# A change to a kernel

A Trainium2 kernel in Tile for eight cores. Each change is traced through the code before it is run; then its result is given, and at the end why.

## The inputs

From the reference program:

~~~python
kernel_name = 'mk_prb_d2_jaxref_r8_97765e'
~~~

The reference program's inputs, by name, type and shape, before any split over the cores:

~~~text
L0_attn_x: bfloat16 [4, 1024, 128]
L0_attn_wq: bfloat16 [128, 128]
L0_attn_aq: bfloat16 [16, 128]
L0_attn_bq: bfloat16 [128, 16]
L0_attn_wk: bfloat16 [128, 128]
L0_attn_ak: bfloat16 [16, 128]
L0_attn_bk: bfloat16 [128, 16]
L0_attn_wv: bfloat16 [128, 128]
L0_attn_av: bfloat16 [16, 128]
L0_attn_bv: bfloat16 [128, 16]
L0_attn_wo: bfloat16 [128, 128]
L0_attn_ao: bfloat16 [16, 128]
L0_attn_bo: bfloat16 [128, 16]
L0_ffn_Wr: bfloat16 [128, 8]
L0_ffn_W1: bfloat16 [8, 128, 512]
L0_ffn_W2: bfloat16 [8, 512, 128]
L0_ffn_W3: bfloat16 [8, 128, 512]
L1_attn_W: bfloat16 [768, 128]
L1_attn_b: bfloat16 [768]
L1_attn_Wd: bfloat16 [128, 256]
L1_ffn_gate_w: bfloat16 [128, 8]
L1_ffn_gate_b: bfloat16 [8]
L1_ffn_w1: bfloat16 [8, 128, 512]
L1_ffn_b1: bfloat16 [8, 512]
L1_ffn_w2: bfloat16 [8, 512, 128]
L1_ffn_b2: bfloat16 [8, 128]
~~~

## The kernel

This version passes the check below.

~~~python
import concourse.bass as bass
from concourse import mybir
from concourse.masks import make_identity
AF = mybir.ActivationFunctionType
ALU = mybir.AluOpType
BF = mybir.dt.bfloat16
F32 = mybir.dt.float32
U32 = mybir.dt.uint32
AX = mybir.AxisListType
ET = mybir.EngineType
GROUPS = [
    [(0, 0, 512)],
    [(1, 0, 448), (7, 448, 64)],
    [(2, 0, 384), (6, 384, 128)],
    [(3, 0, 320), (5, 320, 192)],
    [(4, 0, 256)],
]
def input_shard_spec():
    return {"L0_attn_x": (("core_a", "core_b"), None, None)}
def kernel(tc, ins, outs):
    nc = tc.nc
    V, S, G, T = nc.vector, nc.scalar, nc.gpsimd, nc.tensor
    with tc.sbuf_pool(name="cst", bufs=1) as cst, tc.sbuf_pool(name="wk", bufs=2) as wk:
        _body(tc, nc, V, S, G, T, cst, wk, ins, outs)
def _body(tc, nc, V, S, G, T, cst, wk, ins, outs):
    ins = {k: v[tuple(slice(None) for _ in v.shape)] for k, v in ins.items()}
    def sb(name, shape, dt=F32):
        return cst.tile(list(shape), dt, name=name)
    ld = nc.sync.dma_start
    x_all = sb("x_all", [128, 8, 128], BF)
    w4 = sb("w4", [128, 4, 128], BF)
    a4 = sb("a4", [16, 4, 128], BF)
    b4 = sb("b4", [128, 4, 16], BF)
    wr_b = sb("wr_b", [128, 2, 8], BF)
    W1 = sb("W1", [128, 8, 512], BF)
    W3 = sb("W3", [128, 8, 512], BF)
    W2 = sb("W2", [128, 8, 4, 128], BF)
    U1 = sb("U1", [128, 8, 512], BF)
    U2 = sb("U2", [128, 8, 4, 128], BF)
    x_src = ins["L0_attn_x"].rearrange("b (m h q c) d -> (b h) m q (c d)", h=2, q=16, c=4)
    for h in range(2):
        [nc.scalar, nc.sync][h].dma_start(out=x_all[:, 4 * h:4 * h + 4, :].rearrange("p c d -> p (c d)"), in_=x_src[h])
    def ld_w(i):
        n = "kqvo"[i]
        ld(out=w4[:, i, :], in_=ins["L0_attn_w" + n])
        ld(out=b4[:, i, :], in_=ins["L0_attn_b" + n])
        ld(out=a4[:, i, :], in_=ins["L0_attn_a" + n])
    def ld_w13(e, n):
        ld(out=W1[:, e:e + n], in_=ins["L0_ffn_W1"][e:e + n].rearrange("e d f -> d e f"))
        ld(out=W3[:, e:e + n], in_=ins["L0_ffn_W3"][e:e + n].rearrange("e d f -> d e f"))
    ld_w(0)
    ld_w(1)
    ld_w(2)
    ld(out=wr_b[:, 0, :], in_=ins["L0_ffn_Wr"])
    ld_w13(0, 2)
    ld_w(3)
    ld(out=W2[:, 0:4], in_=ins["L0_ffn_W2"][0:4].rearrange("e (p b) d -> p e b d", b=4))
    ld_w13(2, 2)
    ld(out=wr_b[:, 1, :], in_=ins["L1_ffn_gate_w"])
    wg = sb("wg", [128, 6, 128], BF)
    ld(out=wg[:], in_=ins["L1_attn_W"].rearrange("(k p) d -> p k d", p=128))
    wd = sb("wd", [128, 256], BF)
    ld(out=wd[:], in_=ins["L1_attn_Wd"])
    gb_b = sb("gb_b", [1, 8], BF)
    ld(out=gb_b[:], in_=ins["L1_ffn_gate_b"].unsqueeze(0))
    b2_b = sb("b2_b", [8, 128], BF)
    ld(out=b2_b[:], in_=ins["L1_ffn_b2"])
    bg_b = sb("bg_b", [128, 6], BF)
    ld(out=bg_b[:], in_=ins["L1_attn_b"].rearrange("(k p) -> p k", p=128))
    b1_b = sb("b1_b", [128, 8, 4], BF)
    ld(out=b1_b[:], in_=ins["L1_ffn_b1"].rearrange("e (p b) -> p e b", b=4))
    ld_w13(4, 4)
    ld(out=W2[:, 4:8], in_=ins["L0_ffn_W2"][4:8].rearrange("e (p b) d -> p e b d", b=4))
    for e in range(0, 8, 4):
        ld(out=U1[:, e:e + 4], in_=ins["L1_ffn_w1"][e:e + 4].rearrange("e d f -> d e f"))
        ld(out=U2[:, e:e + 4], in_=ins["L1_ffn_w2"][e:e + 4].rearrange("e (p b) d -> p e b d", b=4))
    vaug = sb("vaug", [128, 8, 4, 4, 32], BF)
    id_f = sb("id_f", [128, 128])
    make_identity(nc, id_f[:])
    id_b = sb("id_b", [128, 128], BF)
    G.tensor_copy(id_b[:], id_f[:])
    msk2 = sb("msk2", [128, 2, 64], BF)
    G.memset(msk2[:], 1.0)
    G.affine_select(out=msk2[:], in_=msk2[:], pattern=[[64, 2], [1, 64]], compare_op=ALU.is_ge, fill=0.0, base=0, channel_multiplier=-1)
    iota8 = sb("iota8", [128, 8])
    G.iota(iota8[:], pattern=[[1, 8]], base=0, channel_multiplier=0, allow_small_or_imprecise_dtypes=True)
    ones1 = sb("ones1", [1, 128])
    G.memset(ones1[:], 1.0)
    perm = sb("perm", [128, 2, 128], BF)
    kmask = sb("kmask", [128, 4])
    msk = sb("msk", [128, 1, 64], BF)
    C = sb("C", [128, 2, 17])
    def ln_rs(mv, rs):
        V.tensor_scalar(out=rs, in0=mv, scalar1=1e-5, scalar2=None, op0=ALU.add)
        S.activation(rs, rs, AF.Ln)
        S.activation(rs, rs, AF.Exp, scale=-0.5)
    def ln_apply(eng, out, x, m, r):
        eng.tensor_scalar(out=out, in0=x, scalar1=m, scalar2=r, op0=ALU.subtract, op1=ALU.mult)
    def router(lg, x32, wr, name, bias=None, eps=False, use_tanh=False, mm=True):
        for c in range(4) if mm else ():
            T.matmul(lg[:, c, :], lhsT=x32[:, c, :], rhs=wr, start=True, stop=bias is None)
            if bias is not None:
                T.matmul(lg[:, c, :], lhsT=ones1[:], rhs=bias, start=False, stop=True)
        l = sb(name + "l", [128, 4, 8])
        V.tensor_copy(l[:], lg[:])
        mx = sb(name + "mx", [128, 4, 8])
        ix = sb(name + "ix", [128, 4, 8], U32)
        for c in range(4):
            V.max(out=mx[:, c, :], in_=l[:, c, :])
        ex = sb(name + "ex", [128, 4, 8])
        V.tensor_tensor(out=ex[:], in0=mx[:], in1=mx[:, :, 0:1].broadcast_to([128, 4, 8]), op=ALU.subtract)
        for c in range(4):
            V.max_index(out=ix[:, c, :], in_max=mx[:, c, :], in_values=l[:, c, :])
        ixf = sb(name + "ixf", [128, 4, 2])
        V.tensor_copy(ixf[:], ix[:, :, 0:2])
        cb = sb(name + "cb", [128, 4, 8])
        cb2 = sb(name + "cb2", [128, 4, 8])
        io = iota8[:].unsqueeze(1).broadcast_to([128, 4, 8])
        for k, t in ((0, cb), (1, cb2)):
            V.tensor_tensor(out=t[:], in0=io, in1=ixf[:, :, k:k + 1].broadcast_to([128, 4, 8]), op=ALU.is_equal)
        yield
        if use_tanh:
            S.activation(ex[:], ex[:], AF.Tanh, scale=0.5)
        else:
            S.activation(ex[:], ex[:], AF.Exp)
        yield
        if use_tanh:
            om = sb(name + "om", [128, 4, 8])
            V.tensor_scalar(out=om[:], in0=ex[:], scalar1=-1.0, scalar2=1.0, op0=ALU.mult, op1=ALU.add)
            V.reciprocal(om[:], om[:])
            V.scalar_tensor_tensor(out=ex[:], in0=ex[:], scalar=1.0, in1=om[:], op0=ALU.add, op1=ALU.mult)
        den = sb(name + "den", [128, 4, 1])
        V.tensor_tensor(out=den[:], in0=ex[:, :, 0:1], in1=ex[:, :, 1:2], op=ALU.add)
        if eps:
            sm = sb(name + "sm", [128, 4, 1])
            V.reduce_sum(out=sm[:], in_=ex[:], axis=AX.X)
            V.scalar_tensor_tensor(out=den[:], in0=sm[:], scalar=1e-9, in1=den[:], op0=ALU.mult, op1=ALU.add)
        V.reciprocal(den[:], den[:])
        w = sb(name + "w", [128, 4, 2])
        V.tensor_tensor(out=w[:], in0=ex[:, :, 0:2], in1=den[:].broadcast_to([128, 4, 2]), op=ALU.mult)
        for k, t in ((0, cb), (1, cb2)):
            V.tensor_tensor(out=t[:], in0=t[:], in1=w[:, :, k:k + 1].broadcast_to([128, 4, 8]), op=ALU.mult)
        V.tensor_tensor(out=cb[:], in0=cb[:], in1=cb2[:], op=ALU.add)
        yield cb
    cbd = nc.dram_tensor("cbd", [8, 512], F32)
    with tc.manual_schedule(engines={ET.Activation, ET.PE, ET.DVE, ET.Pool}):
        pid_v = V.partition_id()
        h_v = pid_v % 2
        h_t = T.partition_id() % 2
        V.reduce_sum(out=kmask[:], in_=id_f[:].rearrange("p (i j d) -> p j i d", j=4, d=8), axis=AX.XY)
        V.tensor_copy(msk[:], msk2[:, bass.ds(h_v, 1), :])
        for j in range(4):
            o = 16 * (j % 2) + 8
            G.memset(vaug[:, :, j, :, o:o + 8], 1.0)
        G.memset(perm[:], 0.0)
        for k in range(2):
            G.tensor_copy(perm[:, k, :].rearrange("p (i jj r) -> p i jj r", jj=2, r=16)[:, :, :, 0:8], id_b[:].rearrange("p (i k jj d) -> p k i jj d", k=2, jj=2, d=8)[:, k])
        S.preload_act_table_set("natural_log_exp_and_others")
        with tc.psum_pool(name="ps", bufs=1) as ps:
            def bank(name, shape=(128, 512), dt=F32):
                return ps.tile(list(shape), dt, name=name, tag="hg", bufs=3)
            def bank2(name, shape=(128, 2, 512), dt=F32):
                return ps.tile(list(shape), dt, name=name, tag="sc", bufs=2)
            def bankc(name, shape=(128, 512), dt=F32):
                return ps.tile(list(shape), dt, name=name, tag="cy")
            wm = bankc("wm")
            def warm(n):
                for _ in range(n):
                    T.matmul(wm[:, 0:128], lhsT=id_b[:], rhs=id_b[:], start=True, stop=True)
            bT = sb("bT", [16, 4, 128], BF)
            WT = sb("WT", [128, 4, 128], BF)
            fold_t = []
            def fold_a(lo, hi, ev):
                bt = bank("bt", (16, 4, 128), BF)
                fold_t.append(bt)
                for i in range(lo, hi):
                    T.transpose(bt[:, i, :], b4[:, i, :], id_b[:])
                ev(bT[:, lo:hi], bt[:, lo:hi])
            def fold_b(lo, hi, ev):
                wt = bank("wt", (128, 4, 128))
                for i in range(lo, hi):
                    T.matmul(wt[:, i, :], lhsT=w4[:, i, :], rhs=id_b[:], start=True, stop=False)
                    T.matmul(wt[:, i, :], lhsT=a4[:, i, :], rhs=bT[:, i, :], start=False, stop=True)
                ev(WT[:, lo:hi], wt[:, lo:hi])
            def s_16th(o, i):
                S.activation(o, i, AF.Copy, scale=1.0 / 16)
            def v_16th(o, i):
                V.tensor_scalar(out=o, in0=i, scalar1=1.0 / 16, scalar2=None, op0=ALU.mult)
            st = sb("st", [128, 8, 6])
            mva = sb("mva", [128, 8, 2])
            rsa = sb("rsa", [128, 8, 1])
            nmr = sb("nmr", [128, 8, 1])
            xna = sb("xna", [128, 8, 128], BF)
            xaT = sb("xaT", [128, 2, 512], BF)
            pta = [bank2("pta%d" % h, (128, 4, 128), BF) for h in range(2)]
            warm(16)
            fold_a(0, 3, lambda o, i: None)
            for h in range(2):
                lo, hi = 4 * h, 4 * h + 4
                for c in range(lo, hi):
                    V.bn_stats(out=st[:, c, :], in_=x_all[:, c, :])
                for c in range(lo, hi):
                    V.bn_aggr(out=mva[:, c, :], in_=st[:, c, :])
                ln_rs(mva[:, lo:hi, 1:2], rsa[:, lo:hi])
            V.scalar_tensor_tensor(out=nmr[:, 0:2], in0=mva[:, 0:2, 0:1], scalar=-1.0, in1=rsa[:, 0:2], op0=ALU.mult, op1=ALU.mult)
            for c in range(2):
                S.activation(xna[:, c, :], x_all[:, c, :], AF.Identity, bias=nmr[:, c, :], scale=rsa[:, c, :])
            s_16th(bT[:, 0:3], fold_t[0][:, 0:3])
            warm(6)
            fold_b(0, 3, S.copy)
            S.preload_act_table_set("exp_and_others")
            for c in range(2, 8):
                ln_apply(V, xna[:, c, :], x_all[:, c, :], mva[:, c, 0:1], rsa[:, c, :])
            for h in range(2):
                for c in range(4):
                    T.transpose(pta[h][:, c, :], xna[:, 4 * h + c, :], id_b[:])
                V.tensor_copy(xaT[:, h, :].rearrange("d (p c) -> d c p", c=4), pta[h][:])
                warm(4)
            xo16 = sb("xo16", [128, 512], BF)
            KT = sb("KT", [128, 1024], BF)
            KTm = sb("KTm", [128, 4, 1024], BF)
            def kview(t, h):
                return t.rearrange("d (m h r) -> d m h r", h=2, r=64)[:, :, h, :]
            pks = []
            for h in range(2):
                pk = bank("pk")
                T.matmul(pk[:], lhsT=WT[:, 0, :], rhs=xaT[:, h, :], start=True, stop=True)
                pks.append(pk[:].rearrange("d (m r) -> d m r", r=64))
            pq = bank("pq")
            T.matmul(pq[:].unsqueeze(1), lhsT=WT[:, 1, :], rhs=xaT[:, bass.ds(h_t, 1), :], start=True, stop=True)
            QT = sb("QT", [128, 512], BF)
            V.tensor_scalar(out=kview(KTm[:, 0, :], 0), in0=pks[0], scalar1=kmask[:, 0:1], scalar2=None, op0=ALU.mult)
            S.activation(kview(KTm[:, 0, :], 1), pks[1], AF.Copy, scale=kmask[:, 0:1])
            V.tensor_copy(QT[:], pq[:])
            V.tensor_copy(kview(KT[:], 0), pks[0])
            V.tensor_copy(kview(KT[:], 1), pks[1])
            for j in range(4):
                o = 16 * (1 - j % 2)
                V.memset(vaug[:, :, j, :, o:o + 16], 0.0)
            V.tensor_copy(xo16[:].unsqueeze(1), xaT[:, bass.ds(h_v, 1), :])
            xoc16 = sb("xoc16", [128, 4, 128], BF)
            xoc = xoc16[:].rearrange("d c p -> d (c p)")
            warm(6)
            steps = [(j, gi, i2) for j in range(4) for gi in range(5) for i2 in range(2)]
            NS = len(steps)
            sct, Pt, cur = {}, {}, {}
            def score(s):
                j, gi, i2 = steps[s]
                sc = bank2("scr")
                for kb, off, n in GROUPS[gi]:
                    for k in range(2):
                        i = 2 * i2 + k
                        T.matmul(sc[:, k, off:off + n], lhsT=KTm[32 * i:32 * i + 32, j, 128 * kb:128 * kb + 128], rhs=QT[32 * i:32 * i + 32, 512 - n:512], start=True, stop=True)
                sct[s] = sc
            def expo(s):
                j, gi, i2 = steps[s]
                if i2 == 0:
                    Pt[(j, gi)] = wk.tile([128, 4, 512], BF, name="P", tag="P", bufs=7)
                P = Pt[(j, gi)]
                wid = GROUPS[gi][-1][1] + GROUPS[gi][-1][2]
                S.activation(P[:, 2 * i2:2 * i2 + 2, 0:wid], sct.pop(s)[:, :, 0:wid], AF.Exp, bias=-25.0, scale=1.0 / 8.0 ** 0.5)
                if i2 == 1:
                    eng = V if s == NS - 1 else G
                    for kb, off, n in GROUPS[gi]:
                        eng.tensor_tensor(out=P[:, :, off:off + 64], in0=P[:, :, off:off + 64], in1=msk[:].broadcast_to([128, 4, 64]), op=ALU.mult)
            cds = []
            def pv_group(q):
                j, gi = divmod(q, 5)
                P = Pt.pop((j, gi))
                first, last = (j % 2 == 0 and gi == 0), (j % 2 == 1 and gi == 4)
                if first:
                    cur["ctx"] = bankc("ctx")
                ctx = cur["ctx"]
                for kb, off, n in GROUPS[gi]:
                    for i in range(4):
                        T.matmul(ctx[32 * i:32 * i + 32, 512 - n:512], lhsT=vaug[:, kb, j, i, :], rhs=P[:, i, off:off + n], start=first, stop=last, skip_group_check=True)
                if last:
                    cd = sb("cd%d" % (j // 2), [128, 512])
                    V.tensor_copy(cd[:], ctx[:])
                    cds.append(cd)
            hts, acs, xcs = {}, {}, {}
            def xc(e):
                cB = wk.tile([128, 512], F32, name="cB", tag="cB", bufs=3)
                nc.sync.dma_start(out=cB[:], in_=cbd[e:e + 1, :].partition_broadcast(128).rearrange("p o l -> p (o l)"))
                xcs[e] = sb("xc%d" % e, [128, 512], BF)
                G.tensor_tensor(out=xcs[e][:], in0=xo32[:].rearrange("d c p -> d (c p)"), in1=cB[:], op=ALU.mult)
            def ffn_ph(b):
                e, f = divmod(b, 4)
                ph = bank("ph")
                T.matmul(ph[:], lhsT=W1[:, e, f::4], rhs=xoc, start=True, stop=True)
                t = wk.tile([128, 512], F32, name="t", tag="f32", bufs=4)
                S.activation(t[:], ph[:], AF.Tanh, scale=0.5)
                u = wk.tile([128, 512], F32, name="u", tag="uu", bufs=7)
                V.scalar_tensor_tensor(out=u[:], in0=t[:], scalar=1.0, in1=ph[:], op0=ALU.add, op1=ALU.mult)
                hts[b] = u
            def ffn_pg(b):
                e, f = divmod(b, 4)
                pg = bank("pg")
                T.matmul(pg[:], lhsT=W3[:, e, f::4], rhs=xcs[e][:], start=True, stop=True)
                ac = wk.tile([128, 512], BF, name="ac", tag="ac", bufs=18)
                V.tensor_tensor(out=ac[:], in0=hts.pop(b)[:], in1=pg[:], op=ALU.mult)
                acs[b] = ac
            def ffn_y(b, y, first, last):
                e, f = divmod(b, 4)
                ac = acs.pop(b)
                for c in range(4):
                    T.matmul(y[:, c, :], lhsT=ac[:, 128 * c:128 * c + 128], rhs=W2[:, e, f, :], start=first and c == 0, stop=last and c == 3, skip_group_check=True)
            x_own = sb("x_own", [128, 4, 128], BF)
            mvo = sb("mvo", [128, 4, 1])
            rso = sb("rso", [128, 4, 1])
            xn = sb("xn", [128, 4, 128])
            xo32 = sb("xo32", [128, 4, 128])
            wr = sb("wr", [128, 2, 8])
            WgT = sb("WgT", [128, 6, 128], BF)
            WdT = sb("WdT", [128, 2, 128], BF)
            Wo = sb("Wo", [128, 2, 128], BF)
            y_sb = sb("y_sb", [128, 4, 128])
            cns, st8 = [], {}
            def own():
                V.tensor_copy(x_own[:], x_all[:, bass.ds(4 * h_v, 4), :])
                V.tensor_copy(mvo[:], mva[:, bass.ds(4 * h_v, 4), 0:1])
                V.tensor_copy(rso[:], rsa[:, bass.ds(4 * h_v, 4), :])
                for c in range(4):
                    ln_apply(V, xn[:, c, :], x_own[:, c, :], mvo[:, c, :], rso[:, c, :])
                V.tensor_copy(wr[:], wr_b[:])
                V.tensor_copy(xoc16[:], xo16[:].rearrange("d (p c) -> d c p", c=4))
            def own_T():
                pt = bank("pt", (128, 4, 128))
                for c in range(4):
                    T.transpose(pt[:, c, :], xn[:, c, :], id_f[:])
                V.tensor_copy(xo32[:], pt[:])
            def values(n):
                pv = bank("pv", (128, 4, 128))
                for k in range(4):
                    kb = 4 * n + k
                    for h in range(2):
                        T.matmul(pv[64 * h:64 * h + 64, k, :], lhsT=xaT[:, h, 64 * kb:64 * kb + 64], rhs=WT[:, 2, :], start=True, stop=True)
                pvr = pv[:].rearrange("p k (i j d) -> p k i j d", j=4, d=8)
                for j in range(4):
                    o = 16 * (j % 2)
                    V.tensor_copy(vaug[:, 4 * n:4 * n + 4, j, :, o:o + 8], pvr[:, :, :, j, :])
            def ktm(j):
                V.tensor_scalar(out=KTm[:, j, :], in0=KT[:], scalar1=kmask[:, j:j + 1], scalar2=None, op0=ALU.mult)
            def logits0(lo, hi):
                if lo == 0:
                    st8["lg"] = bank("lgt", (128, 4, 8))
                for c in range(lo, hi):
                    T.matmul(st8["lg"][:, c, :], lhsT=xo32[:, c, :], rhs=wr[:, 0, :], start=True, stop=True)
                if hi == 4:
                    st8["r"] = router(st8["lg"], xo32, wr[:, 0, :], "r0", mm=False)
                    next(st8["r"])
            def router_act():
                next(st8["r"])
            def router_end():
                st8["cb"] = next(st8["r"])
            def combine_bcast():
                cbT_p = bank("cbT_p", (8, 4, 128))
                for c in range(4):
                    T.transpose(cbT_p[:, c, :], st8["cb"][:, c, :], id_f[:])
                cbT0 = sb("cbT0", [8, 4, 128])
                V.tensor_scalar(out=cbT0[:], in0=cbT_p[:], scalar1=0.5, scalar2=None, op0=ALU.mult)
                nc.sync.dma_start(out=cbd[:, :], in_=cbT0[:].rearrange("e c p -> e (c p)"))
            def l1_wg():
                wgp = bank("wgp", (128, 6, 128), BF)
                for k in range(6):
                    T.transpose(wgp[:, k, :], wg[:, k, :], id_b[:])
                V.tensor_copy(WgT[:], wgp[:])
            def l1_wd():
                wdp = bank("wdp", (128, 2, 128), BF)
                for k in range(2):
                    T.transpose(wdp[:, k, :], wd[:, 128 * k:128 * k + 128], id_b[:])
                V.tensor_scalar(out=WdT[:], in0=wdp[:], scalar1=0.5, scalar2=None, op0=ALU.mult)
            def out_weights():
                wop = bank("wop", (128, 2, 128))
                for k in range(2):
                    T.matmul(wop[:, k, :], lhsT=perm[:, k, :], rhs=WT[:, 3, :], start=True, stop=True)
                V.tensor_copy(Wo[:], wop[:])
            def norm_a(k):
                dt_ = bank("dt_", (128, 4, 8))
                for c in range(4):
                    T.matmul(dt_[:, c, :], lhsT=cds[k][:, c::4], rhs=id_f[:, 8::16], start=True, stop=True)
                rd = sb("rd%d" % k, [128, 4, 8])
                V.reciprocal(rd[:], dt_[:])
                rdx = wk.tile([128, 4, 8, 16], F32, name="rdx", tag="f32", bufs=4)
                V.tensor_copy(rdx[:], rd[:].unsqueeze(3).broadcast_to([128, 4, 8, 16]))
                st8["rdx%d" % k] = rdx
            def norm_b(k):
                rb = bank("rb")
                for c in range(4):
                    T.matmul(rb[:, 128 * c:128 * c + 128], lhsT=st8["rdx%d" % k][:, c].rearrange("p a r -> p (a r)"), rhs=id_f[:], start=True, stop=True)
                cn = sb("cn%d" % k, [128, 4, 128], BF)
                V.tensor_tensor(out=cn[:], in0=cds[k][:].rearrange("k (p c) -> k c p", c=4), in1=rb[:].rearrange("k (c p) -> k c p", c=4), op=ALU.mult)
                cns.append(cn)
            def out_proj(k, y, last):
                for c in range(4):
                    T.matmul(y[:, c, :], lhsT=cns[k][:, c, :], rhs=Wo[:, k, :], start=False, stop=last and c == 3, skip_group_check=True)
            def l1_consts():
                V.tensor_scalar(out=bgh[:], in0=bg_b[:], scalar1=0.5, scalar2=None, op0=ALU.mult)
                V.tensor_scalar(out=bgp[:], in0=bg_b[:], scalar1=0.5, scalar2=None, op0=ALU.add)
                V.tensor_copy(gbf[:], gb_b[:])
                V.tensor_copy(b1f[:], b1_b[:])
                V.tensor_copy(b2f[:], b2_b[:])
                V.memset(C[:], 1.0)
            bgh = sb("bgh", [128, 6])
            bgp = sb("bgp", [128, 6])
            gbf = sb("gbf", [1, 8])
            b1f = sb("b1f", [128, 8, 4])
            b2f = sb("b2f", [8, 128])
            fill = {
                0: [lambda: values(0)],
                1: [own_T],
                2: [lambda: values(1), lambda: logits0(0, 2)],
                3: [lambda: logits0(2, 4)],
                5: [router_act, router_end],
                6: [combine_bcast],
                7: [lambda: ktm(1)],
                8: [lambda: ktm(2)],
                11: [lambda: fold_a(3, 4, v_16th)],
                12: [lambda: ktm(3)],
                13: [lambda: fold_b(3, 4, V.tensor_copy)],
                15: [out_weights],
                17: [l1_wg],
                18: [l1_wd],
                20: [l1_consts],
                26: [lambda: norm_a(0)],
                29: [lambda: norm_b(0)],
            }
            F0, P0 = 12, 13
            pvq, nb, ng, ny, window, wlast = 0, 0, 0, 0, None, 0
            score(0)
            own()
            for s in range(NS):
                if s + 1 < NS:
                    score(s + 1)
                expo(s)
                for f in fill.get(s, []):
                    f()
                if 9 <= s < 17:
                    xc(s - 9)
                if s >= F0 and nb < 32:
                    ffn_ph(nb)
                    nb += 1
                if window is None:
                    for _ in range(2):
                        if pvq < 20 and 2 * pvq + 4 <= s and len(cds) < 2:
                            pv_group(pvq)
                            pvq += 1
                            if len(cds) == 1 and ny == 0:
                                window = bankc("yw", (128, 4, 128))
                                wlast = ng
                                break
                else:
                    for _ in range(2):
                        if ny < wlast:
                            ffn_y(ny, window, ny == 0, ny == wlast - 1)
                            ny += 1
                    if ny == wlast:
                        V.tensor_tensor(out=y_sb[:], in0=x_own[:], in1=window[:], op=ALU.add)
                        window = None
                if s >= P0:
                    for _ in range(2):
                        if ng < nb:
                            ffn_pg(ng)
                            ng += 1
            yl = bank2("yl", (128, 4, 128))
            for c in range(4):
                T.matmul(yl[:, c, :], lhsT=id_f[:], rhs=y_sb[:, c, :], start=c == 0, stop=False, skip_group_check=True)
            def ffn_step(k):
                nonlocal nb, ng, ny
                if nb < 32:
                    ffn_ph(nb)
                    nb += 1
                for _ in range(k):
                    if ny < ng:
                        ffn_y(ny, yl, False, False)
                        ny += 1
                if ng < nb:
                    ffn_pg(ng)
                    ng += 1
            while pvq < 20:
                pv_group(pvq)
                pvq += 1
                ffn_step(2)
            out_proj(0, yl, False)
            norm_a(1)
            ffn_step(4)
            norm_b(1)
            while ny < 32:
                ffn_step(4)
            S.preload_act_table_set("natural_log_exp_and_others")
            out_proj(1, yl, True)
            x1 = sb("x1", [128, 4, 128])
            st1 = sb("st1", [128, 4, 6])
            mv1 = sb("mv1", [128, 4, 2])
            rs1 = sb("rs1", [128, 4, 1])
            xn1 = sb("xn1", [128, 4, 128])
            for c in range(4):
                V.bn_stats(out=st1[:, c, :], in_=yl[:, c, :])
            for c in range(4):
                V.bn_aggr(out=mv1[:, c, :], in_=st1[:, c, :])
            ln_rs(mv1[:, :, 1:2], rs1[:])
            S.preload_act_table_set("gelu_and_others")
            pt1 = bank("pt1", (128, 4, 128))
            for c in range(4):
                ln_apply(V, xn1[:, c, :], yl[:, c, :], mv1[:, c, 0:1], rs1[:, c, :])
                T.transpose(pt1[:, c, :], xn1[:, c, :], id_f[:])
            S.copy(x1[:], yl[:])
            xp16 = sb("xp16", [128, 4, 128], BF)
            xp32 = sb("xp32", [128, 4, 128])
            for n in range(2):
                [V.tensor_copy, S.copy][n](xp16[:, 2 * n:2 * n + 2], pt1[:, 2 * n:2 * n + 2])
            V.tensor_copy(xp32[:], pt1[:])
            xpl = xp16[:].rearrange("d c p -> d p c")
            xpc = xp16[:].rearrange("d c p -> d (c p)")
            phs, accs, ys = {}, {}, {}
            def l1_ph(b):
                e, f = divmod(b, 4)
                ph = bank("ph")
                T.matmul(ph[:], lhsT=U1[:, e, f::4], rhs=xpc, start=True, stop=True)
                phs[b] = ph
            def l1_act(b):
                e, f = divmod(b, 4)
                ac = wk.tile([128, 512], BF, name="ac", tag="ac", bufs=18)
                S.activation(ac[:], phs.pop(b)[:], AF.Gelu, bias=b1f[:, e, f:f + 1])
                accs[b] = ac
            def l1_y(b):
                e, f = divmod(b, 4)
                if f == 0:
                    ys[e] = bank2("y", (128, 4, 128))
                y = ys[e]
                ac = accs.pop(b)
                for c in range(4):
                    T.matmul(y[:, c, :], lhsT=ac[:, 128 * c:128 * c + 128], rhs=U2[:, e, f, :], start=f == 0 and c == 0, stop=f == 3 and c == 3, skip_group_check=True)
                if f == 3:
                    for c in range(4):
                        V.scalar_tensor_tensor(out=x1[:, c, :], in0=y[:, c, :], scalar=cb1[:, c, e:e + 1], in1=x1[:, c, :], op0=ALU.mult, op1=ALU.add)
            Ft = sb("Ft", [128, 2, 512])
            Ut = sb("Ut", [128, 2, 512])
            gts = [(g, k) for g in range(2) for k in range(3)]
            zt = {}
            def gate_mm(n):
                g, k = gts[n]
                z = bank("z")
                T.matmul(z[:], lhsT=WgT[:, 2 * k + g, :], rhs=xpl, start=True, stop=True)
                zt[n] = z
            def gate_act(n):
                g, k = gts[n]
                t = wk.tile([128, 512], F32, name="t", tag="f32", bufs=4)
                S.activation(t[:], zt[n][:], AF.Tanh, bias=bgh[:, 2 * k + g:2 * k + g + 1], scale=0.5)
                zt[n] = (zt[n], t)
                if k == 0:
                    V.tensor_scalar(out=Ft[:, g, :], in0=t[:], scalar1=0.5, scalar2=0.5, op0=ALU.mult, op1=ALU.add)
                if k == 2:
                    sg = wk.tile([128, 512], F32, name="sg", tag="f32", bufs=4)
                    V.tensor_scalar(out=sg[:], in0=t[:], scalar1=0.5, scalar2=0.5, op0=ALU.mult, op1=ALU.add)
                    V.scalar_tensor_tensor(out=sg[:], in0=zt[n][0][:], scalar=bgp[:, 4 + g:5 + g], in1=sg[:], op0=ALU.add, op1=ALU.max)
                    V.scalar_tensor_tensor(out=Ut[:, g, :], in0=zt[n - 1][1][:], scalar=1.0, in1=sg[:], op0=ALU.add, op1=ALU.mult)
            for n in range(3):
                gate_mm(n)
            for n in range(6):
                gate_act(n)
                if n + 3 < 6:
                    gate_mm(n + 3)
                else:
                    l1_ph(n - 3)
            lg1 = bankc("lg1", (128, 4, 8))
            r1 = router(lg1, xp32, wr[:, 1, :], "r1", bias=gbf[:], eps=True, use_tanh=True)
            next(r1)
            next(r1)
            cb1 = next(r1)
            cbp = bankc("cbp", (8, 4, 128))
            Fs = cst.tile([128, 2, 8], F32, name="Fs")
            V.tensor_copy(Fs[:], Ft[:, :, 0::64])
            ex = cst.tile([128, 2, 2, 8], F32, name="ex")
            Fr = Ft[:].rearrange("p g (m r) -> p g m r", r=64)
            for g in range(2):
                V.tensor_reduce(out=ex[:, 1, g, :], in_=Fr[:, g], axis=AX.X, op=ALU.mult)
            V.memset(Ft[:, :, 0::64], 0.0)
            hl = cst.tile([128, 2, 512], F32, name="hl")
            for g in range(2):
                V.tensor_tensor_scan(out=hl[:, g, :], data0=Ft[:, g, :], data1=Ut[:, g, :], initial=0.0, op0=ALU.mult, op1=ALU.add)
            V.tensor_copy(ex[:, 0], hl[:, :, 63::64])
            exg = cst.tile([128, 8, 32], F32, name="exg")
            with tc.collective(replica_groups=[list(range(8))], shared_outs=[exg[:]], sems=1) as cc:
                (recv,) = cc.sems
                cc.remote_dma_broadcast_einops(exg[:], ex[:].rearrange("p a g m -> p (a g m)"), remote_sem=recv, repeat="R p f -> S p R f")
                cc.wait_inc(recv, 16, acquire=[exg[:]])
            seq = cst.tile([128, 2, 2, 8, 2], F32, name="seq")
            pr = exg[:].rearrange("p (b h) f -> p b h f", h=2)[:, bass.ds(pid_v // 2, 1)]
            V.tensor_copy(seq[:].rearrange("p a g m h -> p h (a g m)"), pr.rearrange("p b h f -> p (b h) f"))
            for g in range(2):
                V.tensor_tensor_scan(out=C[:, g, 1:17], data0=seq[:, 1, g].rearrange("p m h -> p (m h)"), data1=seq[:, 0, g].rearrange("p m h -> p (m h)"), initial=1.0, op0=ALU.mult, op1=ALU.add)
            car = cst.tile([128, 2, 8], F32, name="car")
            V.tensor_tensor(out=car[:].unsqueeze(3), in0=C[:, :, 0:16].rearrange("p g (m h) -> p g m h", h=2)[:, :, :, bass.ds(h_v, 1)], in1=Fs[:].unsqueeze(3), op=ALU.mult)
            V.tensor_tensor(out=Ut[:, :, 0::64], in0=Ut[:, :, 0::64], in1=car[:], op=ALU.add)
            hb = cst.tile([128, 2, 512], BF, name="hb")
            for g in range(2):
                V.tensor_tensor_scan(out=hb[:, g, :], data0=Ft[:, g, :], data1=Ut[:, g, :], initial=0.0, op0=ALU.mult, op1=ALU.add)
            for b in range(32):
                l1_act(b)
                if b + 3 < 32:
                    l1_ph(b + 3)
                if b >= 1:
                    l1_y(b - 1)
                if b == 10:
                    for c in range(4):
                        T.transpose(cbp[:, c, :], cb1[:, c, :], id_f[:])
                    cbT = sb("cbT", [8, 4, 128])
                    V.tensor_copy(cbT[:], cbp[:])
                if b == 28:
                    pz = bankc("pz", (128, 4, 128))
                    for c in range(4):
                        T.matmul(pz[:, c, :], lhsT=cbT[:, c, :], rhs=b2f[:], start=True, stop=False)
                        for g in range(2):
                            T.matmul(pz[:, c, :], lhsT=hb[:, g, c::4], rhs=WdT[:, g, :], start=False, stop=g == 1)
                    V.tensor_tensor(out=x1[:], in0=x1[:], in1=pz[:], op=ALU.add)
            ob = sb("ob", [128, 4, 128], BF)
            l1_y(31)
            V.tensor_copy(ob[:], x1[:])
            og = W1
            with tc.collective(replica_groups=[list(range(8))], shared_outs=[og[:]], sems=1) as cc:
                (recv,) = cc.sems
                cc.remote_dma_broadcast_einops(og[:], ob[:].rearrange("p c d -> p (c d)"), remote_sem=recv, repeat="R p f -> S p R f")
                cc.wait_inc(recv, 16, acquire=[og[:]])
            ov = outs[0].rearrange("b (m h q c) d -> b h m q (c d)", h=2, q=16, c=4)
            for r in range(8):
                [nc.sync, nc.scalar][r % 2].dma_start(out=ov[r // 2, r % 2], in_=og[:, r, :])
~~~

## The check

Each version is built for the chip and then run in the instruction-level simulator with its race detector on. The run must end, and the outputs must be finite and agree with the reference within bounds. A version can fail by a data race, a semaphore race, a deadlock, NaN or inf, wrong values, a read of memory that it has not written, or a refusal by the build. The simulator fills memory that was never written with NaN and refuses most reads of bytes that still belong to an earlier tile. Tile gives a tile its slot at its first write; tiles of one tag take their slots in the order in which the code first writes them, while other ready work may be reordered; a deadlock over slots is found when the kernel is built.

## Change 1, to the kernel above

~~~diff
--- before.py
+++ after.py
@@ -152,6 +152,7 @@
         for j in range(4):
             o = 16 * (j % 2) + 8
             G.memset(vaug[:, :, j, :, o:o + 8], 1.0)
+            G.memset(vaug[:, :, j, :, 24 - o:40 - o], 0.0)
         G.memset(perm[:], 0.0)
         for k in range(2):
             G.tensor_copy(perm[:, k, :].rearrange("p (i jj r) -> p i jj r", jj=2, r=16)[:, :, :, 0:8], id_b[:].rearrange("p (i k jj d) -> p k i jj d", k=2, jj=2, d=8)[:, k])
@@ -194,7 +195,7 @@
             xaT = sb("xaT", [128, 2, 512], BF)
             pta = [bank2("pta%d" % h, (128, 4, 128), BF) for h in range(2)]
             warm(16)
-            fold_a(0, 3, lambda o, i: None)
+            fold_a(0, 2, lambda o, i: None)
             for h in range(2):
                 lo, hi = 4 * h, 4 * h + 4
                 for c in range(lo, hi):
@@ -202,12 +203,14 @@
                 for c in range(lo, hi):
                     V.bn_aggr(out=mva[:, c, :], in_=st[:, c, :])
                 ln_rs(mva[:, lo:hi, 1:2], rsa[:, lo:hi])
+                if h == 0:
+                    s_16th(bT[:, 0:2], fold_t[0][:, 0:2])
             V.scalar_tensor_tensor(out=nmr[:, 0:2], in0=mva[:, 0:2, 0:1], scalar=-1.0, in1=rsa[:, 0:2], op0=ALU.mult, op1=ALU.mult)
             for c in range(2):
                 S.activation(xna[:, c, :], x_all[:, c, :], AF.Identity, bias=nmr[:, c, :], scale=rsa[:, c, :])
-            s_16th(bT[:, 0:3], fold_t[0][:, 0:3])
-            warm(6)
-            fold_b(0, 3, S.copy)
+            warm(3)
+            fold_b(0, 2, S.copy)
+            warm(14)
             S.preload_act_table_set("exp_and_others")
             for c in range(2, 8):
                 ln_apply(V, xna[:, c, :], x_all[:, c, :], mva[:, c, 0:1], rsa[:, c, :])
@@ -215,7 +218,7 @@
                 for c in range(4):
                     T.transpose(pta[h][:, c, :], xna[:, 4 * h + c, :], id_b[:])
                 V.tensor_copy(xaT[:, h, :].rearrange("d (p c) -> d c p", c=4), pta[h][:])
-                warm(4)
+                warm(3)
             xo16 = sb("xo16", [128, 512], BF)
             KT = sb("KT", [128, 1024], BF)
             KTm = sb("KTm", [128, 4, 1024], BF)
@@ -234,9 +237,6 @@
             V.tensor_copy(QT[:], pq[:])
             V.tensor_copy(kview(KT[:], 0), pks[0])
             V.tensor_copy(kview(KT[:], 1), pks[1])
-            for j in range(4):
-                o = 16 * (1 - j % 2)
-                V.memset(vaug[:, :, j, :, o:o + 16], 0.0)
             V.tensor_copy(xo16[:].unsqueeze(1), xaT[:, bass.ds(h_v, 1), :])
             xoc16 = sb("xoc16", [128, 4, 128], BF)
             xoc = xoc16[:].rearrange("d c p -> d (c p)")
@@ -407,27 +407,29 @@
             b1f = sb("b1f", [128, 8, 4])
             b2f = sb("b2f", [8, 128])
             fill = {
-                0: [lambda: values(0)],
-                1: [own_T],
-                2: [lambda: values(1), lambda: logits0(0, 2)],
-                3: [lambda: logits0(2, 4)],
-                5: [router_act, router_end],
-                6: [combine_bcast],
-                7: [lambda: ktm(1)],
-                8: [lambda: ktm(2)],
-                11: [lambda: fold_a(3, 4, v_16th)],
-                12: [lambda: ktm(3)],
-                13: [lambda: fold_b(3, 4, V.tensor_copy)],
-                15: [out_weights],
-                17: [l1_wg],
-                18: [l1_wd],
-                20: [l1_consts],
+                1: [lambda: values(0)],
+                2: [lambda: values(1)],
+                4: [own_T],
+                6: [lambda: logits0(0, 2)],
+                7: [lambda: logits0(2, 4), lambda: ktm(1)],
+                9: [router_act, router_end],
+                10: [combine_bcast],
+                14: [lambda: ktm(2)],
+                17: [lambda: fold_a(3, 4, v_16th)],
+                16: [lambda: ktm(3)],
+                18: [lambda: fold_b(3, 4, V.tensor_copy)],
+                19: [out_weights],
+                21: [l1_wg],
+                22: [l1_wd],
+                23: [l1_consts],
                 26: [lambda: norm_a(0)],
                 29: [lambda: norm_b(0)],
             }
-            F0, P0 = 12, 13
+            F0, P0 = 11, 15
             pvq, nb, ng, ny, window, wlast = 0, 0, 0, 0, None, 0
+            fold_a(2, 3, v_16th)
             score(0)
+            fold_b(2, 3, V.tensor_copy)
             own()
             for s in range(NS):
                 if s + 1 < NS:
@@ -435,8 +437,10 @@
                 expo(s)
                 for f in fill.get(s, []):
                     f()
-                if 9 <= s < 17:
-                    xc(s - 9)
+                if s < 4:
+                    warm(6)
+                if 12 <= s < 20:
+                    xc(s - 12)
                 if s >= F0 and nb < 32:
                     ffn_ph(nb)
                     nb += 1
~~~

### Trace

1. The hunks in order.
   - `G.memset(vaug[:, :, j, :, 24 - o:40 - o], 0.0)` is added on Pool; a DVE zero loop over `vaug` is removed later.
   - `fold_a(0, 3)` becomes `fold_a(0, 2)`: PSUM tag `hg`, `bt`.
   - `s_16th(bT[:, 0:2], ...)` moves into the `h == 0` trip.
   - `fold_b(0, 3)` becomes `fold_b(0, 2)`: tile `wt`, `WT[:, 0:2]`. The warm counts change.
   - `fill` is renumbered; `F0, P0` go from 12, 13 to 11, 15.
   - `fold_a(2, 3, v_16th)` and `fold_b(2, 3, V.tensor_copy)` are placed around `score(0)`.
   - `warm(6)` is issued for `s < 4`: tile `wm`, tag `cy`, one slot.
   - `xc` moves from steps 9–16 to 12–19: tag `cB`.

2. Does the new memset cover the bytes the removed loop covered? For even j, `o` = 8, so 24-o:40-o is 16:32; the removed loop had 16*(1-0) = 16, so 16:32. For odd j, `o` = 24, giving 0:16; the removed loop gave 0:16. The ones are at 8:16 (even) and 24:32 (odd). `values` writes 0:8 (even) and 16:24 (odd). For odd j, 16:24 lies outside both memsets, and for even j 0:8 does too. All 32 columns are written, with no overlap. The operand is SBUF, which Pool may write. `vaug` is first read in `pv_group(0)` at s = 4, and Tile tracks that read-after-write across engines, so the removal drops no needed wait.

3. Does anything read the third slice before it exists? `fold_t[0]` is the first `bt`; slices 0:2 are transposed and 0:2 are read. `fold_b(0, 2)` uses `bT` 0 and 1, both written by `s_16th`. The early consumers are `WT[:, 0]` (pk) and `WT[:, 1]` (pq). `WT[:, 2]` is first read in `values(0)` at s = 1. Its writer `fold_b(2, 3, V.tensor_copy)` stands before the loop, fed by `fold_a(2, 3)`, which writes `bT[:, 2:3]`. In that call `wt` is written only at i = 2 and read only at `[:, 2:3]`. Everything is written before its read.

4. Can the three `hg` slots lock up at the start under program order? First writes go bt→A, wt→B, pk0→C, pk1→A, pq→B, bt(2)→B, wt(2)→C. pk1 needs `s_16th`, earlier on ScalarE. pq needs `S.copy` of `wt`, earlier too. bt(2) needs the DVE `QT` copy of pq, before it. wt(2) needs both DVE reads of pk0 (the `KTm` scale and the `KT` copy), again earlier. PE order is transpose, `score(0)`, `fold_b`; `score(0)` needs `KTm` and `QT`, and neither waits on a later PE instruction. No cycle forms.

5. Is `s_16th` inside the `h` loop harmful on ScalarE? It sits after Ln and Exp of h = 0 and waits for two PE transposes that follow only `warm(16)`. PE waits there on `b4` loads and nothing from ScalarE. Copy is filler in every table set according to the Trainium skill (ScalarE activation tables), so no set is missing. For accumulation, each `fold_b` slice does start=True then start=False back to back, so a bank-wide clear of bits hits no open group.

6. Does `wm` still own its slot when `warm(6)` runs in the loop? Tag `cy` has one slot, and the next tile is `ctx`, first written in `pv_group(0)`. Its condition `2 * pvq + 4 <= s` first holds at s = 4. The warms run at s = 0, 1, 2, 3, so the last write to `wm` precedes `ctx`. The margin is exact, and it holds.

7. The fill moves, against consumers.
   - `ktm(1)` at 7: score(10) is issued at s = 9. `ktm(2)` at 14: score(20) at s = 19. `ktm(3)` at 16: score(30) at s = 29.
   - `values(0)` and `values(1)` at 1 and 2: first `vaug` read at 4.
   - `own_T` at 4 gives `xo32`; logits at 6 and 7; the generator's first `next` at 7, second and third at 9; `combine_bcast` at 10; `xc(0)` at 12.
   - `lg` occupies an `hg` slot from 6 to 7, with no other `hg` tile between.
   - `fold_a(3, 4)` 17, `fold_b(3, 4)` 18, `out_weights` 19.
   - The dict order of keys 17 and 16 has no effect, since `fill.get(s, [])` looks up by key.
   Each producer comes first.

8. Does `ffn_pg` find its `xcs` and can `uu` overflow? After step s, nb = s - 10. ph runs at 11, 12, 13, 14, 15, so five `u` are held before the first pg at 15, against 7 slots. ng is then 2, 4, 6, 8 at s = 15 to 18, and nb = 8 at 18; afterwards ng = nb. pg(4) at s = 17 uses `xcs[1]`, made at 13; pg(8) at 19 uses `xcs[2]`, made at 14; pg(28) at 39 uses `xcs[7]`, made at 19. All present.

9. Does the shifted window run `ac` (18 slots) or `P` (7 slots) into a deadlock? q = 9 is done at s = 22, before that step's pg, so wlast = ng = 11. Window trips at s = 23 to 28 give ny = 2, 4, 6, 8, 10, 11, and the window closes at 28. At s = 39, pg(28) takes the slot of ac 10, read by `ffn_y(10)` at s = 28: free, with none to spare. After the loop ny = 11; each `ffn_step(2)` issues y(11), y(12) before pg(29), which needs ac 11; pg(30) needs 12 and pg(31) needs 13, both read earlier.
   For `P`, groups 14, 15 and 16 need groups 7, 8, 9, done by s = 22. Group 17 at s = 34 needs q = 10, done at 29; group 18 at 36 needs 11 (29); group 19 at 38 needs 12 (30). The second `ctx` is first written at 29, after the window's add at 28. No wait points forward.

10. `f32` tag: `rdx` is written at 26, then t at 26, 27, 28; the t of 29 takes the slot of the t of 26, and `norm_b(0)`, the last reader of `rdx`, stands before it in the same step's fill. `norm_a(0)` needs `cds[0]`, made at 22. Pool's `xc(0)` waits on the `cB` load, which needs `cbd` from s = 10, all earlier work; three `cB` slots are freed by Pool in order. The cycle question closes here as well.

11. Weighing: no fault was followed to a failure. The riskiest new access is `warm(6)` into `wm` inside the loop, closed by `2 * pvq + 4 <= s`; next is the exact fit of `ac` at pg(28), closed by wlast = 11. Arithmetic is unchanged apart from which engine scales and copies slices and how many of the `ffn_y` sums go into the window. The forecast is that the version passes.

Verdict before the run: it passes the check (chance of passing: 90 in 100).

### Result

The version passed the check.

## Why change 1 passed

A near version deadlocked:

~~~text
concourse.bass_interp.DeadlockException: Deadlock detected!
Tile ctx_447 (needed by I-448, InstMatmult from kernel.py::276) is waiting for a slot of tag 'cy' of pool 'ps' (bufs=1); all of that tag's slots are held by wm_192.
If the tiles on a line above must be live at the same time, raise bufs= for their tag or give some of them another tag.
Core 0, ins I-449, InstMatmult from kernel.py::276 deadlocked waiting for instruction I-448, InstMatmult from kernel.py::276 to start in instruction I-449
Core 0, ins I-450, InstMatmult from kernel.py::276 deadlocked waiting for instruction I-449, InstMatmult from kernel.py::276 to start in instruction I-450
[cut]
~~~

From that version to this one:

~~~diff
--- before.py
+++ after.py
@@ -438,5 +438,5 @@
                 for f in fill.get(s, []):
                     f()
-                if s < 6:
+                if s < 4:
                     warm(6)
                 if 12 <= s < 20:
~~~

The easiest break was the single slot of tag `cy`. `bankc` allocates from a pool with `bufs=1`, and `wm` and `ctx` share that tag. In the main loop the warm-up matmuls stand before the `pv_group` calls of the same trip, and the first `pv_group` is met when `2 * pvq + 4 <= s` with pvq = 0, so at s = 4. With `if s < 4:` the last `warm(6)` is at s = 3. Every write of `wm` therefore precedes the first write of `ctx`, the slot is released, and `ctx` takes it.

The near version had `if s < 6:`. It also wrote `wm` at s = 4, before `ctx` in that trip, which is harmless. At s = 5 it wrote `wm` again, after `ctx` on the same PE queue. The release of `wm` depends on all its accessors, so `ctx` waited for matmuls queued behind it. The message shows the wait: `ctx_447` waits for tag `cy`, all slots "held by wm_192", and the following matmuls wait behind I-448.

The rule, that a tile gives up its slot only after its last access, comes from how Tile works; the message names only the waiting tile and the holder. The build of that version ended with no program. That `s < 5` would also fit follows from the loop order; it was not run.

On a chip. No chip run of this version is shown, and a pass in the simulator leaves that open.

The trace in hindsight. The forecast was right. Step 6 decided it: it named tag `cy`, the single slot and the condition that first holds at s = 4. Its "The margin is exact" is false: at s = 4 the `if` with `warm(6)` still comes before `pv_group(0)`, so one more trip would fit, and s = 5 is the first harmful one. Step 5 cites "ScalarE activation tables" for copy as filler in every set; that statement is on the page ScalarE: Activation LUTs. Step 9's "each `ffn_step(2)`" holds only for the first call: the second issues y(13), y(14) and pg(30), and pg(31) comes in the first `ffn_step(4)`; its conclusion stands. The other counts recompute: five `u` held at s = 15, wlast = 11, the window closed at s = 28, pg(28) taking ac 10's slot. The pass settles the doubts over `hg`, `ac`, `P` and `f32` for the simulator. No step rested on left-out lines.

To carry over. When filler matmuls into an old PSUM tile are added inside a loop, find the trip and position at which the next tile of its one-slot tag is first written, and check that no filler write comes after it on the same queue.
